# A change to a kernel

A Trainium2 kernel in Tile for eight cores. Each change is traced through the code before it is run; then its result is given, and at the end why.

## The inputs

From the reference program:

~~~python
kernel_name = 'mk_xattn_ffn_d1_seqx_r4_b990bf'
~~~

The reference program's inputs, by name, type and shape, before any split over the cores:

~~~text
x: bfloat16 [4, 512, 512]
ctx_2048: bfloat16 [4, 1024, 512]
L0_xattn_Wq: bfloat16 [512, 512]
L0_xattn_Wg: bfloat16 [512, 512]
L0_xattn_bg: bfloat16 [512]
L0_xattn_Wkv: bfloat16 [1024, 512]
L0_xattn_Wo: bfloat16 [512, 512]
L0_ffn_Wr: bfloat16 [512, 8]
L0_ffn_We: bfloat16 [8, 512, 512]
L0_ffn_be: bfloat16 [8, 512]
~~~

## The kernel

This version passes the check below.

~~~python
import contextlib
from concourse import bass, mybir
from concourse.libnrt import (
    PhysicalAddress,
    get_dma_mask_from_physical,
    logical_to_physical_core_id,
)
BF = mybir.dt.bfloat16
F32 = mybir.dt.float32
AF = mybir.ActivationFunctionType
ALU = mybir.AluOpType
WARM = 24
WARM2 = 6
EPS2_HI = 134.0 * 2.0**-26
def input_shard_spec():
    return {
        "x": (("core_a", "core_b"), "hbm", None),
        "ctx_2048": (("core_a", "core_b"), "hbm", None),
    }
def kernel(tc, ins, outs):
    ET = mybir.EngineType
    with tc.manual_schedule(engines={ET.PE, ET.Activation, ET.DVE, ET.SP, ET.Pool}):
        _body(tc, ins, outs)
def _body(tc, ins, outs):
    nc = tc.nc
    out = outs[0]
    x, ctx = ins["x"], ins["ctx_2048"]
    Wq, Wg, bg = ins["L0_xattn_Wq"], ins["L0_xattn_Wg"], ins["L0_xattn_bg"]
    Wkv, Wo = ins["L0_xattn_Wkv"], ins["L0_xattn_Wo"]
    Wr, We, be = ins["L0_ffn_Wr"], ins["L0_ffn_We"], ins["L0_ffn_be"]
    groups = [list(range(8))]
    with (
        tc.sbuf_pool(name="const", bufs=1) as cp,
        tc.sbuf_pool(name="work", bufs=2) as wp,
        tc.psum_pool(name="ps", bufs=4) as pp,
        contextlib.ExitStack() as es,
    ):
        def mm_tile(shape, name):
            return pp.tile(shape, F32, tag="mm", bufs=4, name=name)
        def tp_tile(shape, name, dt=BF):
            return pp.tile(shape, dt, tag="tp", bufs=2, name=name)
        wkT = cp.tile([128, 4, 512], BF, name="wkT")
        wvT = cp.tile([128, 4, 512], BF, name="wvT")
        wqT = cp.tile([128, 4, 512], BF, name="wqT")
        wgT = cp.tile([128, 4, 512], BF, name="wgT")
        xT = cp.tile([128, 4, 256], BF, name="xT")
        woT = cp.tile([128, 4, 512], BF, name="woT")
        ctxT = cp.tile([128, 4, 512], BF, name="ctxT")
        ctx_sb = cp.tile([128, 4, 512], BF, name="ctx_sb")
        x_sb = cp.tile([128, 2, 512], BF, name="x_sb")
        wo_sb = cp.tile([128, 4, 512], BF, name="wo_sb")
        we_sb = [cp.tile([128, 4, 512], BF, name=f"we_sb{e}") for e in range(8)]
        wr_sb = cp.tile([128, 4, 8], BF, name="wr_sb")
        be_sb = cp.tile([16, 512], BF, name="be_sb")
        bg4 = cp.tile([4, 128], BF, name="bg4")
        def rows(ap):
            return ap.rearrange("(j p) d -> p j d", p=128)
        def load_T(dst, src, r0, r1, d0=0):
            nc.sync.dma_start(out=dst[:, :, d0 : d0 + r1 - r0], in_=src[r0:r1, :], transpose=True)
        ctx_r = rows(ctx[0])
        nc.sync.dma_start(out=ctx_sb[:, 0:2, :], in_=ctx_r[:, 0:2, :])
        load_T(wkT, Wkv, 0, 256)
        load_T(wkT, Wkv, 256, 512, 256)
        nc.sync.dma_start(out=ctx_sb[:, 2:4, :], in_=ctx_r[:, 2:4, :])
        load_T(wvT, Wkv, 512, 1024)
        load_T(wqT, Wq, 0, 512)
        load_T(wgT, Wg, 0, 512)
        load_T(xT, x[0], 0, 256)
        load_T(woT, Wo, 0, 512)
        nc.sync.dma_start(out=wo_sb[:], in_=rows(Wo))
        def load_expert(e, after=None):
            ld = nc.sync.dma_start(out=we_sb[e][:], in_=rows(We[e]))
            if after is not None:
                tc.add_manual_dep(
                    ld.ins, after.ins.name,
                    mybir.DependencyInfo(mybir.DependencyClass.Sync, mybir.DependencyReason.DATA),
                    reason="the exchange goes first on the DMA engines")
        ident = cp.tile([128, 128], BF, name="ident")
        ones = cp.tile([128, 128], BF, name="ones")
        mhalf = cp.tile([128, 1], F32, name="mhalf")
        nc.vector.memset(ones[:], 1.0)
        nc.vector.memset(mhalf[:], -0.5)
        nc.gpsimd.affine_select(
            out=ident[:], in_=ones[:], compare_op=ALU.is_equal, fill=0.0, base=0,
            pattern=[[-1, 128]], channel_multiplier=1,
        )
        bd = cp.tile([128, 4, 128], BF, name="bd")
        ksc = cp.tile([128, 64], BF, name="ksc")
        nc.vector.memset(bd[:], 0.0)
        nc.vector.memset(ksc[:], 0.0)
        va = [cp.tile([128, 16, 33], BF, name=f"va{s}") for s in range(4)]
        for s in range(4):
            nc.gpsimd.memset(va[s][:, :, 32:33], 1.0)
        nmean_w = cp.tile([128, 128], BF, name="nmean_w")
        nc.vector.memset(nmean_w[:], -1.0 / 512.0)
        mean_w = cp.tile([128, 1], BF, name="mean_w")
        nc.vector.memset(mean_w[:], 1.0 / 512.0)
        wrx = cp.tile([128, 4, 18], BF, name="wrx")
        nc.vector.memset(wrx[:, :, 8:9], 1.0 / 512.0)
        nc.vector.memset(wrx[:, :, 17:18], 0.0)
        eps_parts = []
        for i, v in enumerate((EPS2_HI, 2e-6 - EPS2_HI)):
            ep_ = cp.tile([1, 32], BF, name=f"eps_part{i}")
            nc.vector.memset(ep_[:], v)
            eps_parts.append(ep_)
        nc.gpsimd.memset(be_sb[:], 0.0)
        nc.sync.dma_start(out=be_sb[0:8, :], in_=be[:, :])
        sel = cp.tile([16, 8, 128], BF, name="sel")
        nc.gpsimd.tensor_copy(out=sel[:], in_=ident[0:16, 8:16].unsqueeze(2).to_broadcast([16, 8, 128]))
        nc.gpsimd.dma_start(out=wr_sb[:], in_=rows(Wr))
        nc.gpsimd.dma_start(out=bg4[:], in_=bg.rearrange("(g p) -> g p", p=128))
        warm = mm_tile([128, 128], "warm")
        for _ in range(WARM):
            nc.tensor.matmul(warm[:], lhsT=ones[:], rhs=ones[:], start=True, stop=True)
        dve_pid = nc.vector.partition_id()
        def evac(eng, dst, src):
            if eng == "v":
                nc.vector.tensor_copy(out=dst, in_=src)
            else:
                nc.scalar.copy(out=dst, in_=src)
        def transpose_rows(src, dst, eng):
            ps = tp_tile([128, 4, 128], "tp_ps")
            for dt in range(4):
                nc.tensor.transpose(ps[:, dt, :], src[:, dt * 128 : dt * 128 + 128], ident[:])
            evac(eng, dst, ps[:])
        chunks = [(0, 0, 256), (0, 256, 256), (1, 0, 256), (1, 256, 128), (1, 384, 64), (1, 448, 64)]
        kva = cp.tile([128, 8, 132], BF, name="kva")
        allr = [cp.tile([128, 7, n], BF, name=f"allr{c}") for c, (t, f0, n) in enumerate(chunks)]
        kvpool = tc.psum_pool(name="kvpool", bufs=1)
        kp_ = kvpool.__enter__()
        kvps = kp_.tile([128, 4, 33], F32, name="kvps")
        def k_mm(s, kp=None, f0=0, n=512):
            kp = kp or mm_tile([128, 512], "kp")
            for dt in range(4):
                nc.tensor.matmul(
                    kp[:, f0 : f0 + n], lhsT=ctxT[:, dt, s * 128 : s * 128 + 128], rhs=wkT[:, dt, f0 : f0 + n],
                    start=dt == 0, stop=dt == 3)
            return kp
        def k_exp(kp):
            ek = wp.tile([128, 512], BF, name="ek")
            nc.scalar.activation(ek[:], kp[:], AF.Exp)
            return ek
        def k_ev(kp):
            return k_phi(kp, k_exp(kp))
        def k_phi(kp, ek):
            rk = wp.tile([128, 512], BF, name="rk")
            nc.vector.tensor_scalar(out=rk[:], in0=ek[:], scalar1=1.0, scalar2=None, op0=ALU.min)
            kf = wp.tile([128, 512], BF, name="kf", bufs=4)
            nc.vector.scalar_tensor_tensor(out=kf[:], in0=kp[:], scalar=0.0, in1=rk[:], op0=ALU.max, op1=ALU.add)
            return kf
        def v_tile(s):
            vp = mm_tile([128, 16, 32], "vp")
            for dt in range(4):
                nc.tensor.matmul(vp[:], lhsT=ctxT[:, dt, s * 128 : s * 128 + 128], rhs=wvT[:, dt, :], start=dt == 0, stop=dt == 3)
            nc.scalar.copy(out=va[s][:, :, 0:32], in_=vp[:])
        def kv_acc(s, kf):
            for g in range(4):
                for j in range(4):
                    h = 4 * g + j
                    nc.tensor.matmul(
                        kvps[32 * j : 32 * j + 32, g, :], lhsT=kf[:, h * 32 : h * 32 + 32], rhs=va[s][:, h, :],
                        start=(s == 0 and g == 0), stop=(s == 3), skip_group_check=True,
                    )
        def stats(src):
            st = wp.tile([128, 6], F32, name="bn_st")
            nc.vector.bn_stats(out=st[:], in_=src)
            mv = wp.tile([128, 2], F32, name="bn_mv")
            nc.vector.bn_aggr(out=mv[:], in_=st[:])
            return mv
        def rstd(mv):
            ve = wp.tile([128, 1], F32, name="bn_ve")
            nc.gpsimd.tensor_scalar_add(ve[:], mv[:, 1:2], 1e-5)
            rs = wp.tile([128, 1], F32, name="bn_rs")
            nc.gpsimd.tensor_tensor(out=rs[:], in0=ve[:], in1=mhalf[:], op=ALU.pow)
            return rs
        xns = []
        def normalize(t):
            xn = wp.tile([128, 512], BF, name="xn")
            nc.vector.tensor_scalar(out=xn[:], in0=x_sb[:, t, :], scalar1=mvs_x[t][:, 0:1], scalar2=rss_x[t][:], op0=ALU.subtract, op1=ALU.mult)
            xns.append(xn)
        transpose_rows(ctx_sb[:, 0, :], ctxT[:, :, 0:128], "v")
        transpose_rows(ctx_sb[:, 1, :], ctxT[:, :, 128:256], "a")
        nc.scalar.dma_start(out=x_sb[:], in_=rows(x[0]))
        for _ in range(WARM2):
            nc.tensor.matmul(warm[:], lhsT=ones[:], rhs=ones[:], start=True, stop=True)
        kp0 = k_mm(0, None, 0, 256)
        kp1 = k_mm(1, None, 0, 256)
        k_mm(0, kp0, 256, 256)
        ek0 = k_exp(kp0)
        transpose_rows(ctx_sb[:, 2, :], ctxT[:, :, 256:384], "v")
        transpose_rows(ctx_sb[:, 3, :], ctxT[:, :, 384:512], "v")
        k_mm(1, kp1, 256, 256)
        ek1 = k_exp(kp1)
        kf0 = k_phi(kp0, ek0)
        kp2 = k_mm(2)
        ek2 = k_exp(kp2)
        kf1 = k_phi(kp1, ek1)
        kp3 = k_mm(3)
        ek3 = k_exp(kp3)
        mvs_x, rss_x, nmx = [], [], []
        for t in range(2):
            mvs_x.append(stats(x_sb[:, t, :]))
            rss_x.append(rstd(mvs_x[t]))
            nm = wp.tile([128, 1], F32, name="nmx")
            nc.gpsimd.tensor_scalar(out=nm[:], in0=mvs_x[t][:, 0:1], scalar1=-1.0, scalar2=None, op0=ALU.mult)
            nmx.append(nm)
        kf2 = k_phi(kp2, ek2)
        v_tile(0)
        normalize(0)
        kf3 = k_phi(kp3, ek3)
        normalize(1)
        v_tile(1)
        kv_acc(0, kf0)
        cps = tp_tile([128, 8], "cps", F32)
        for dt in range(4):
            nc.tensor.matmul(cps[:], lhsT=nmean_w[:], rhs=wr_sb[:, dt, :], start=dt == 0, stop=dt == 3)
        wrc = wp.tile([128, 4, 8], F32, name="wrc")
        nc.vector.tensor_tensor(
            out=wrc[:], in0=wr_sb[:], in1=cps[:].unsqueeze(1).to_broadcast([128, 4, 8]), op=ALU.add)
        nc.vector.tensor_copy(out=wrx[:, :, 0:8], in_=wrc[:])
        nc.vector.tensor_tensor(out=wrx[:, :, 9:17], in0=wrc[:], in1=wrx[:, :, 0:8], op=ALU.subtract)
        bgT = cp.tile([128, 4], F32, name="bgT")
        bps = tp_tile([128, 4], "bps")
        nc.tensor.transpose(bps[:], bg4[:], ident[0:4, 0:4])
        nc.scalar.mul(bgT[:], bps[:], 0.5)
        xnT = cp.tile([128, 4, 256], BF, name="xnT")
        v_tile(2)
        kv_acc(1, kf1)
        transpose_rows(xns[0][:], xnT[:, :, 0:128], "v")
        transpose_rows(xns[1][:], xnT[:, :, 128:256], "v")
        xcs = []
        for t in range(2):
            xc = wp.tile([128, 512], BF, name="xc")
            nc.scalar.activation(xc[:], x_sb[:, t, :], AF.Identity, bias=nmx[t][:], scale=1.0)
            xcs.append(xc)
        v_tile(3)
        kv_acc(2, kf2)
        qf = cp.tile([128, 4, 256], BF, name="qf")
        th = cp.tile([128, 4, 256], BF, name="th")
        def q_proj(g2):
            qp = mm_tile([128, 2, 256], "qp")
            for gg in range(2):
                g = g2 * 2 + gg
                for dt in range(4):
                    nc.tensor.matmul(qp[:, gg, :], lhsT=wqT[:, dt, g * 128 : g * 128 + 128], rhs=xnT[:, dt, :], start=dt == 0, stop=dt == 3)
            return qp
        def q_exp(qp):
            eq = wp.tile([128, 2, 256], BF, name="eq")
            nc.scalar.activation(eq[:], qp[:], AF.Exp)
            return eq
        def q_phi(g2, qp, eq):
            rq = wp.tile([128, 2, 256], BF, name="rq")
            nc.vector.tensor_scalar(out=rq[:], in0=eq[:], scalar1=1.0, scalar2=None, op0=ALU.min)
            nc.vector.scalar_tensor_tensor(out=qf[:, 2 * g2 : 2 * g2 + 2, :], in0=qp[:], scalar=0.0, in1=rq[:], op0=ALU.max, op1=ALU.add)
        def g_mm(g2, ggs, gp=None):
            gp = gp or mm_tile([128, 2, 256], "gp")
            for gg in ggs:
                for dt in range(4):
                    nc.tensor.matmul(
                        gp[:, gg, :], lhsT=wgT[:, dt, (g2 * 2 + gg) * 128 : (g2 * 2 + gg) * 128 + 128], rhs=xnT[:, dt, :],
                        start=dt == 0, stop=dt == 3)
            return gp
        def g_tanh(g2, gp):
            for gg in range(2):
                g = g2 * 2 + gg
                nc.scalar.activation(th[:, g, :], gp[:, gg, :], AF.Tanh, bias=bgT[:, g : g + 1], scale=0.5)
        def g_proj(g2):
            g_tanh(g2, g_mm(g2, [0, 1]))
        woc = cp.tile([128, 4, 512], BF, name="woc")
        def center(g, eng):
            if eng == "a":
                nc.scalar.activation(woc[:, g, :], woT[:, g, :], AF.Identity, bias=ncm[:, g, :], scale=1.0)
            else:
                e = nc.vector if eng == "v" else nc.gpsimd
                e.tensor_scalar(out=woc[:, g, :], in0=woT[:, g, :], scalar1=ws[:, g, 8:9], scalar2=None, op0=ALU.subtract)
        qp0 = q_proj(0)
        eq0 = q_exp(qp0)
        kv_acc(3, kf3)
        kvc = cp.tile([128, 4, 33], BF, name="kvc")
        nc.vector.tensor_copy(out=kvc[:], in_=kvps[:])
        kvpool.__exit__(None, None, None)
        cc = es.enter_context(tc.collective(
            replica_groups=groups, shared_outs=[kva[:]] + [a[:] for a in allr], sems=1 + len(chunks)))
        inc = cc.remote_dma_broadcast_einops(
            kva[:], kvc[:].rearrange("p g e -> p (g e)"), remote_sem=cc.sems[0], repeat="R p f -> S p R f")
        cc.wait_inc(cc.sems[0], inc, acquire=[kva[:]])
        load_expert(0, cc.last_trigger)
        for e in range(1, 8):
            load_expert(e)
        qp1 = q_proj(1)
        eq1 = q_exp(qp1)
        q_phi(0, qp0, eq0)
        wms = tp_tile([128, 4, 18], "wms", F32)
        for g in range(4):
            for o in range(4):
                nc.tensor.matmul(
                    wms[:, g, :], lhsT=wo_sb[:, o, g * 128 : g * 128 + 128], rhs=wrx[:, o, :],
                    start=g == 0 and o == 0, stop=o == 3, skip_group_check=True)
        ws = cp.tile([128, 4, 9], F32, name="ws")
        wow = cp.tile([128, 4, 18], BF, name="wow")
        ncm = cp.tile([128, 4, 1], F32, name="ncm")
        nc.vector.tensor_reduce(
            out=ws[:], in_=wms[:].rearrange("p g (k c) -> p g c k", k=2), axis=mybir.AxisListType.X, op=ALU.add)
        nc.gpsimd.tensor_scalar(out=ncm[:], in0=ws[:, :, 8:9], scalar1=-1.0, scalar2=None, op0=ALU.mult)
        nc.gpsimd.tensor_copy(out=wow[:, :, 0:9], in_=ws[:])
        nc.gpsimd.tensor_tensor(out=wow[:, :, 9:18], in0=ws[:], in1=wow[:, :, 0:9], op=ALU.subtract)
        center(0, "p")
        center(1, "a")
        g_proj(0)
        q_phi(1, qp1, eq1)
        center(3, "p")
        kvs = cp.tile([128, 4, 33], BF, name="kvs")
        pair = (dve_pid // 2) * 2
        nc.vector.tensor_tensor(
            out=kvs[:].rearrange("p g e -> p (g e)"), in0=kva[:, bass.ds(pair, 1), :].rearrange("p o f -> p (o f)"),
            in1=kva[:, bass.ds(pair + 1, 1), :].rearrange("p o f -> p (o f)"), op=ALU.add)
        for j in range(4):
            p = slice(32 * j, 32 * j + 32)
            nc.vector.tensor_scalar(
                out=ksc[p, j : j + 61 : 20], in0=kvs[p, :, 32:33].rearrange("p g o -> p (g o)"),
                scalar1=2.0, scalar2=None, op0=ALU.mult)
        for j in range(4):
            p = slice(32 * j, 32 * j + 32)
            evac("v", bd[p, :, 32 * j : 32 * j + 32], kvs[p, :, 0:32])
        g_proj(1)
        oppool = tc.psum_pool(name="oppool", bufs=1)
        op_ = oppool.__enter__()
        ops = [op_.tile([128, 512], F32, name=f"op{t}") for t in range(2)]
        agT = [cp.tile([128, 4, 128], BF, name=f"agT{t}") for t in range(2)]
        dns = [tp_tile([128, 16], "dn", F32) for t in range(2)]
        for t in range(2):
            for i, ep_ in enumerate(eps_parts):
                nc.tensor.matmul(dns[t][:], lhsT=ones[0:1, :], rhs=ep_[:, 0:16], start=i == 0, stop=False)
        zx = [wp.tile([128, 512], BF, name=f"zx{t}") for t in range(2)]
        def recip_z(t):
            for g in range(4):
                nc.tensor.matmul(dns[t][:], lhsT=qf[:, g, t * 128 : t * 128 + 128], rhs=ksc[:, g * 16 : g * 16 + 16], start=False, stop=g == 3)
            zr = wp.tile([128, 16], BF, name="zr")
            with nc.allow_low_precision("z is a matmul operand"):
                nc.vector.reciprocal(out=zr[:], in_=dns[t][:])
            zrs.append(zr)
        def spread_z(t):
            (nc.vector.tensor_copy, nc.scalar.copy)[t](
                out=zx[t][:].rearrange("p (h e) -> p h e", e=32),
                in_=zrs[t][:].unsqueeze(2).to_broadcast([128, 16, 32]))
        zrs = []
        tgs = []
        def att_num(t):
            ts = slice(t * 128, t * 128 + 128)
            num = mm_tile([128, 4, 128], "num")
            for g in range(4):
                nc.tensor.matmul(num[:, g, :], lhsT=bd[:, g, :], rhs=qf[:, g, ts], start=True, stop=True)
            tg = wp.tile([128, 4, 128], F32, name="tg")
            for g in range(0, 4, 2):
                nc.vector.scalar_tensor_tensor(
                    out=tg[:, g : g + 2, :], in0=th[:, g : g + 2, ts], scalar=1.0, in1=num[:, g : g + 2, :], op0=ALU.add, op1=ALU.mult)
            tgs.append(tg)
        def att_z(t):
            zb = mm_tile([128, 4, 128], "zb")
            for g in range(4):
                nc.tensor.matmul(zb[:, g, :], lhsT=zx[t][:, g * 128 : g * 128 + 128], rhs=ident[:], start=True, stop=True)
            for g in range(0, 4, 2):
                nc.vector.tensor_tensor(
                    out=agT[t][:, g : g + 2, :], in0=tgs[t][:, g : g + 2, :], in1=zb[:, g : g + 2, :], op=ALU.mult)
        x2ps = [op[:].rearrange("p (o s) -> p o s", s=128) for op in ops]
        def x_part(t):
            for o in range(4):
                nc.tensor.matmul(
                    x2ps[t][:, o, :], lhsT=xcs[t][:, o * 128 : o * 128 + 128], rhs=ident[:],
                    start=o == 0, stop=False, skip_group_check=True)
        x2Ts, lgs, rss, lgps, sqs = {}, {}, {}, {}, {}
        def lg_x(t):
            lgps[t] = tp_tile([128, 18], "lg", F32)
            for dt in range(4):
                nc.tensor.matmul(
                    lgps[t][:], lhsT=xT[:, dt, t * 128 : t * 128 + 128], rhs=wrx[:, dt, :], start=dt == 0, stop=False)
        def lg_a(t):
            for g in range(4):
                nc.tensor.matmul(lgps[t][:], lhsT=agT[t][:, g, :], rhs=wow[:, g, :], start=False, stop=g == 3)
        def o_proj(t, eng):
            for h in range(2):
                for o in range(4):
                    for g in (2 * h, 2 * h + 1):
                        nc.tensor.matmul(
                            x2ps[t][:, o, :], lhsT=woc[:, g, o * 128 : o * 128 + 128], rhs=agT[t][:, g, :],
                            start=False, stop=g == 3, skip_group_check=True)
            x2T = wp.tile([128, 4, 128], BF, name="x2T")
            evac(eng, x2T[:], x2ps[t])
            x2Ts[t] = x2T
        def square(t):
            sq = wp.tile([128, 4, 128], BF, name="sq")
            nc.vector.tensor_tensor(out=sq[:], in0=x2Ts[t][:], in1=x2Ts[t][:], op=ALU.mult)
            sqs[t] = sq
        def var(t):
            vps = tp_tile([128, 1], "vps", F32)
            for o in range(4):
                nc.tensor.matmul(vps[:], lhsT=sqs[t][:, o, :], rhs=mean_w[:], start=o == 0, stop=o == 3)
            ve = wp.tile([128, 1], F32, name="bn_ve")
            nc.vector.tensor_scalar_add(ve[:], vps[:], 1e-5)
            rs = wp.tile([128, 1], F32, name="bn_rs")
            nc.gpsimd.tensor_tensor(out=rs[:], in0=ve[:], in1=mhalf[:], op=ALU.pow)
            rss[t] = rs
        def residual(t):
            for o in range(4):
                nc.tensor.matmul(
                    ops[t][:, o * 128 : o * 128 + 128], lhsT=x2Ts[t][:, o, :], rhs=ident[:],
                    start=o == 0, stop=False, skip_group_check=True)
        recip_z(0)
        recip_z(1)
        spread_z(0)
        spread_z(1)
        att_num(0)
        x_part(0)
        x_part(1)
        att_z(0)
        att_num(1)
        att_z(1)
        center(2, "a")
        lg_x(0)
        lg_x(1)
        gts, gbs = {}, {}
        def router(t):
            lg = wp.tile([128, 9], F32, name="lgs")
            nc.vector.tensor_reduce(
                out=lg[:], in_=lgps[t][:].rearrange("p (k c) -> p c k", k=2), axis=mybir.AxisListType.X, op=ALU.add)
            lgs[t] = lg
            lg = lgs[t][:, 0:8]
            m8 = wp.tile([128, 8], F32, name="m8")
            nc.vector.max(out=m8[:], in_=lg)
            lc = wp.tile([128, 8], F32, name="lc")
            nc.vector.tensor_scalar(out=lc[:], in0=lg, scalar1=m8[:, 0:1], scalar2=None, op0=ALU.subtract)
            yield
            nc.vector.memset(m8[:, 2:8], 3.0e38)
            mr = wp.tile([128, 8], F32, name="mr")
            nc.vector.match_replace(out=mr[:], in_to_replace=m8[:], in_values=lg, imm_value=-3.0e38)
            yield
            rs = rss[t]
            ex = wp.tile([128, 8], F32, name="ex")
            nc.scalar.activation(ex[:], lc[:], AF.Exp, scale=rs[:])
            yield
            ge = wp.tile([128, 8], F32, name="ge")
            sm = wp.tile([128, 1], F32, name="sm")
            nc.vector.scalar_tensor_tensor(out=ge[:], in0=mr[:], scalar=-2.9e38, in1=ex[:], op0=ALU.is_lt, op1=ALU.mult, accum_out=sm[:])
            rsm = wp.tile([128, 1], F32, name="rsm")
            nc.vector.reciprocal(out=rsm[:], in_=sm[:])
            g16 = wp.tile([128, 16], BF, name="g16")
            gt = wp.tile([128, 8], F32, name="gt")
            nc.vector.tensor_scalar(out=g16[:, 0:8], in0=ge[:], scalar1=rsm[:], scalar2=None, op0=ALU.mult)
            nc.vector.tensor_scalar(out=g16[:, 8:16], in0=ge[:], scalar1=rsm[:], scalar2=rs[:], op0=ALU.mult, op1=ALU.mult)
            if t == 0:
                nc.vector.tensor_scalar(out=gt[:], in0=ge[:], scalar1=rsm[:], scalar2=rs[:], op0=ALU.mult, op1=ALU.mult)
            gts[t], gbs[t] = gt, g16
            yield
        def gates_tr(t):
            gtp = tp_tile([16, 128], "gtp")
            nc.tensor.transpose(gtp[:], gbs[t][:], ident[:])
            gT = wp.tile([16, 128], BF, name="gT")
            nc.scalar.copy(out=gT[:], in_=gtp[:])
            gTs[t] = gT
        def bias_acc(t):
            nc.tensor.matmul(ops[t][:], lhsT=gTs[t][:], rhs=be_sb[:], start=False, stop=False, skip_group_check=True)
        gTs, gbcs, gxs = {}, [cp.tile([128, 8, 128], BF, name=f"gbc{t}") for t in range(2)], {}
        def spread(t, h):
            gp = tp_tile([128, 4, 128], "gbp", F32)
            for e in range(4):
                nc.tensor.matmul(gp[:, e, :], lhsT=sel[:, 4 * h + e, :], rhs=gTs[t][:], start=True, stop=True)
            nc.scalar.copy(out=gbcs[t][:, 4 * h : 4 * h + 4, :], in_=gp[:])
        def scale_in(t, e):
            gx = wp.tile([128, 4, 128], BF, name="gx", bufs=12)
            nc.vector.tensor_tensor(
                out=gx[:], in0=x2Ts[t][:], in1=gbcs[t][:, e, :].unsqueeze(1).to_broadcast([128, 4, 128]), op=ALU.mult)
            gxs[t, e] = gx
        def acc_mm(t, e, f0=0, n=512):
            for dt in range(4):
                nc.tensor.matmul(
                    ops[t][:, f0 : f0 + n], lhsT=gxs[t, e][:, dt, :], rhs=we_sb[e][:, dt, f0 : f0 + n],
                    start=False, stop=(e == 7 and dt == 3), skip_group_check=True)
        res = [cp.tile([128, n], BF, name=f"res{c}") for c, (t, f0, n) in enumerate(chunks)]
        chain = []
        def exp_mm(e, between=None):
            ep = mm_tile([128, 512], "ep")
            for dt in range(4):
                if dt == 2 and between is not None:
                    between()
                nc.tensor.matmul(ep[:], lhsT=x2Ts[0][:, dt, :], rhs=we_sb[e][:, dt, :], start=dt == 0, stop=dt == 3)
            return ep
        def exp_evac(e, ep):
            acc = wp.tile([128, 512], F32, name="acc", bufs=3)
            if e == 0:
                nc.vector.tensor_scalar(out=acc[:], in0=ep[:], scalar1=gts[0][:, 0:1], scalar2=None, op0=ALU.mult)
            else:
                nc.vector.scalar_tensor_tensor(
                    out=acc[:], in0=ep[:], scalar=gts[0][:, e : e + 1], in1=chain[-1][:], op0=ALU.mult, op1=ALU.add)
            chain.append(acc)
        o_proj(0, "a")
        lg_a(0)
        r0, r1 = router(0), router(1)
        next(r0)
        next(r0)
        square(0)
        o_proj(1, "a")
        lg_a(1)
        next(r1)
        ep0 = exp_mm(0, lambda: var(0))
        square(1)
        next(r1)
        next(r0)
        residual(0)
        var(1)
        next(r0)
        ep1 = exp_mm(1)
        gates_tr(0)
        next(r1)
        residual(1)
        exp_evac(0, ep0)
        next(r1)
        ep2 = exp_mm(2)
        bias_acc(0)
        spread(0, 1)
        exp_evac(1, ep1)
        gates_tr(1)
        ep3 = exp_mm(3)
        scale_in(0, 4)
        scale_in(0, 5)
        bias_acc(1)
        spread(1, 0)
        scale_in(0, 6)
        scale_in(0, 7)
        exp_evac(2, ep2)
        acc_mm(0, 4)
        spread(1, 1)
        acc1 = wp.tile([128, 256], F32, name="acc1")
        nc.scalar.activation(acc1[:], ops[1][:, 256:512], AF.Identity, bias=lgs[1][:, 8:9], scale=1.0)
        exp_evac(3, ep3)
        acc_mm(0, 5)
        acc_mm(0, 6)
        acc_mm(0, 7)
        for e in range(4):
            scale_in(1, e)
        for c in range(2):
            f = slice(256 * c, 256 * c + 256)
            nc.vector.scalar_tensor_tensor(
                out=res[c][:], in0=ops[0][:, f], scalar=lgs[0][:, 8:9], in1=chain[-1][:, f], op0=ALU.add, op1=ALU.add)
        for e in range(4, 8):
            scale_in(1, e)
        for e in range(8):
            acc_mm(1, e, 0, 256)
        nc.vector.tensor_scalar(out=res[2][:], in0=ops[1][:, 0:256], scalar1=lgs[1][:, 8:9], scalar2=None, op0=ALU.add)
        for c in range(3, len(chunks)):
            _, f0, n = chunks[c]
            ep = mm_tile([128, n], "epl")
            for e in range(8):
                for dt in range(4):
                    nc.tensor.matmul(
                        ep[:], lhsT=gxs[1, e][:, dt, :], rhs=we_sb[e][:, dt, f0 : f0 + n],
                        start=(e == 0 and dt == 0), stop=(e == 7 and dt == 3))
            nc.vector.tensor_tensor(out=res[c][:], in0=ep[:], in1=acc1[:, f0 - 256 : f0 - 256 + n], op=ALU.add)
        for arm in tc.SwitchCoreId([mybir.EngineType.Pool], n=512):
            rank = arm.logical % 8
            root = logical_to_physical_core_id(arm.logical - rank, arm.node_id_4, trn_type="TRN2")
            pa = PhysicalAddress.from_phys(root, node_id=arm.node_id_4)
            if rank:
                mask = get_dma_mask_from_physical(arm.pa.phys, root)
                for c in range(len(chunks)):
                    cc.remote_dma(allr[c][:, rank - 1, :], res[c][:], remote_sem=cc.sems[1 + c],
                                  pid=pa.pnc, routing_id=pa.rid, dma_engine_mask=mask)
            else:
                cc.wait_entry_barrier(synchronizes=[a[:] for a in allr])
                masks = [
                    get_dma_mask_from_physical(
                        logical_to_physical_core_id(arm.logical + r, arm.node_id_4, trn_type="TRN2"), root)
                    for r in range(1, 8)
                ]
                tot = sum(bin(m).count("1") for m in masks)
                for c in range(len(chunks)):
                    cc.wait_inc(cc.sems[1 + c], tot, acquire=[allr[c][:]])
        es.close()
        o_r = out.rearrange("b (h t p) f -> p (b h) t f", h=2, t=2, p=128)
        pid = nc.partition_id()
        with tc.If(pid == 0):
            for c, (t, f0, n) in enumerate(chunks):
                nc.sync.dma_start(out=o_r[:, 0, t, f0 : f0 + n], in_=res[c][:])
                nc.sync.dma_start(out=o_r[:, 1:8, t, f0 : f0 + n], in_=allr[c][:])
        oppool.__exit__(None, None, None)
~~~

## The check

Each version is built for the chip and then run in the instruction-level simulator with its race detector on. The run must end, and the outputs must be finite and agree with the reference within bounds. A version can fail by a data race, a semaphore race, a deadlock, NaN or inf, wrong values, a read of memory that it has not written, or a refusal by the build. The simulator fills memory that was never written with NaN and refuses most reads of bytes that still belong to an earlier tile. Tile gives a tile its slot at its first write; tiles of one tag take their slots in the order in which the code first writes them, while other ready work may be reordered; a deadlock over slots is found when the kernel is built.

## Change 1, to the kernel above

~~~diff
--- before.py
+++ after.py
@@ -11,7 +11,6 @@
 ALU = mybir.AluOpType
 WARM = 24
 WARM2 = 6
-EPS2_HI = 134.0 * 2.0**-26
 def input_shard_spec():
     return {
         "x": (("core_a", "core_b"), "hbm", None),
@@ -63,9 +62,9 @@
         load_T(wkT, Wkv, 256, 512, 256)
         nc.sync.dma_start(out=ctx_sb[:, 2:4, :], in_=ctx_r[:, 2:4, :])
         load_T(wvT, Wkv, 512, 1024)
+        load_T(xT, x[0], 0, 256)
         load_T(wqT, Wq, 0, 512)
         load_T(wgT, Wg, 0, 512)
-        load_T(xT, x[0], 0, 256)
         load_T(woT, Wo, 0, 512)
         nc.sync.dma_start(out=wo_sb[:], in_=rows(Wo))
         def load_expert(e, after=None):
@@ -84,10 +83,14 @@
             out=ident[:], in_=ones[:], compare_op=ALU.is_equal, fill=0.0, base=0,
             pattern=[[-1, 128]], channel_multiplier=1,
         )
+        mask = cp.tile([128, 128], BF, name="mask")
+        nc.vector.memset(mask[:], 0.0)
+        for j in range(4):
+            nc.vector.memset(mask[32 * j : 32 * j + 32, 32 * j : 32 * j + 32], 1.0)
         bd = cp.tile([128, 4, 128], BF, name="bd")
-        ksc = cp.tile([128, 64], BF, name="ksc")
-        nc.vector.memset(bd[:], 0.0)
-        nc.vector.memset(ksc[:], 0.0)
+        ksb = cp.tile([128, 4, 128], BF, name="ksb")
+        eps2 = cp.tile([128, 1], F32, name="eps2")
+        nc.vector.memset(eps2[:], 2e-6)
         va = [cp.tile([128, 16, 33], BF, name=f"va{s}") for s in range(4)]
         for s in range(4):
             nc.gpsimd.memset(va[s][:, :, 32:33], 1.0)
@@ -98,17 +101,13 @@
         wrx = cp.tile([128, 4, 18], BF, name="wrx")
         nc.vector.memset(wrx[:, :, 8:9], 1.0 / 512.0)
         nc.vector.memset(wrx[:, :, 17:18], 0.0)
-        eps_parts = []
-        for i, v in enumerate((EPS2_HI, 2e-6 - EPS2_HI)):
-            ep_ = cp.tile([1, 32], BF, name=f"eps_part{i}")
-            nc.vector.memset(ep_[:], v)
-            eps_parts.append(ep_)
         nc.gpsimd.memset(be_sb[:], 0.0)
         nc.sync.dma_start(out=be_sb[0:8, :], in_=be[:, :])
+        nc.gpsimd.dma_start(out=wr_sb[:], in_=rows(Wr))
+        nc.gpsimd.dma_start(out=bg4[:], in_=bg.rearrange("(g p) -> g p", p=128))
+        nc.gpsimd.dma_start(out=x_sb[:], in_=rows(x[0]))
         sel = cp.tile([16, 8, 128], BF, name="sel")
         nc.gpsimd.tensor_copy(out=sel[:], in_=ident[0:16, 8:16].unsqueeze(2).to_broadcast([16, 8, 128]))
-        nc.gpsimd.dma_start(out=wr_sb[:], in_=rows(Wr))
-        nc.gpsimd.dma_start(out=bg4[:], in_=bg.rearrange("(g p) -> g p", p=128))
         warm = mm_tile([128, 128], "warm")
         for _ in range(WARM):
             nc.tensor.matmul(warm[:], lhsT=ones[:], rhs=ones[:], start=True, stop=True)
@@ -161,26 +160,43 @@
                         kvps[32 * j : 32 * j + 32, g, :], lhsT=kf[:, h * 32 : h * 32 + 32], rhs=va[s][:, h, :],
                         start=(s == 0 and g == 0), stop=(s == 3), skip_group_check=True,
                     )
-        def stats(src):
+        mv = cp.tile([128, 2, 2], F32, name="mv")
+        mr3 = cp.tile([128, 2, 3], BF, name="mr3")
+        xcT = cp.tile([128, 4, 256], BF, name="xcT")
+        xnT = cp.tile([128, 4, 256], BF, name="xnT")
+        def stats(t):
             st = wp.tile([128, 6], F32, name="bn_st")
-            nc.vector.bn_stats(out=st[:], in_=src)
-            mv = wp.tile([128, 2], F32, name="bn_mv")
-            nc.vector.bn_aggr(out=mv[:], in_=st[:])
-            return mv
-        def rstd(mv):
-            ve = wp.tile([128, 1], F32, name="bn_ve")
-            nc.gpsimd.tensor_scalar_add(ve[:], mv[:, 1:2], 1e-5)
-            rs = wp.tile([128, 1], F32, name="bn_rs")
-            nc.gpsimd.tensor_tensor(out=rs[:], in0=ve[:], in1=mhalf[:], op=ALU.pow)
-            return rs
-        xns = []
-        def normalize(t):
-            xn = wp.tile([128, 512], BF, name="xn")
-            nc.vector.tensor_scalar(out=xn[:], in0=x_sb[:, t, :], scalar1=mvs_x[t][:, 0:1], scalar2=rss_x[t][:], op0=ALU.subtract, op1=ALU.mult)
-            xns.append(xn)
+            nc.vector.bn_stats(out=st[:], in_=x_sb[:, t, :])
+            nc.vector.bn_aggr(out=mv[:, t, :], in_=st[:])
+        def mean_rstd():
+            nc.gpsimd.tensor_copy(out=mr3[:, :, 0:1], in_=mv[:, :, 0:1])
+            nc.gpsimd.tensor_tensor(out=mr3[:, :, 1:2], in0=mv[:, :, 0:1], in1=mr3[:, :, 0:1], op=ALU.subtract)
+            ve = wp.tile([128, 2, 1], F32, name="bn_ve2")
+            nc.gpsimd.tensor_scalar_add(ve[:], mv[:, :, 1:2], 1e-5)
+            with nc.allow_low_precision("rstd is a matmul operand"):
+                nc.gpsimd.tensor_tensor(
+                    out=mr3[:, :, 2:3], in0=ve[:], in1=mhalf[:].unsqueeze(1).to_broadcast([128, 2, 1]), op=ALU.pow)
+        def spread_stats():
+            dm = wp.tile([128, 6, 128], BF, name="dm")
+            nc.vector.tensor_tensor(
+                out=dm[:], in0=ident[:].unsqueeze(1).to_broadcast([128, 6, 128]),
+                in1=mr3[:].rearrange("p t k -> p (t k)").unsqueeze(2).to_broadcast([128, 6, 128]), op=ALU.mult)
+            sp = tp_tile([128, 2, 2, 128], "sp", F32)
+            for t in range(2):
+                for i in range(2):
+                    nc.tensor.matmul(sp[:, t, 0, :], lhsT=ones[:], rhs=dm[:, 3 * t + i, :], start=i == 0, stop=i == 1)
+                nc.tensor.matmul(sp[:, t, 1, :], lhsT=ones[:], rhs=dm[:, 3 * t + 2, :], start=True, stop=True)
+            rb = wp.tile([128, 2, 128], BF, name="rb")
+            nc.scalar.copy(out=rb[:], in_=sp[:, :, 1, :])
+            return sp, rb
+        def normalize(t, sp, rb):
+            ts = slice(t * 128, t * 128 + 128)
+            nc.vector.tensor_tensor(
+                out=xcT[:, :, ts], in0=xT[:, :, ts], in1=sp[:, t, 0, :].unsqueeze(1).to_broadcast([128, 4, 128]), op=ALU.subtract)
+            nc.vector.tensor_tensor(
+                out=xnT[:, :, ts], in0=xcT[:, :, ts], in1=rb[:, t, :].unsqueeze(1).to_broadcast([128, 4, 128]), op=ALU.mult)
         transpose_rows(ctx_sb[:, 0, :], ctxT[:, :, 0:128], "v")
         transpose_rows(ctx_sb[:, 1, :], ctxT[:, :, 128:256], "a")
-        nc.scalar.dma_start(out=x_sb[:], in_=rows(x[0]))
         for _ in range(WARM2):
             nc.tensor.matmul(warm[:], lhsT=ones[:], rhs=ones[:], start=True, stop=True)
         kp0 = k_mm(0, None, 0, 256)
@@ -192,25 +208,30 @@
         k_mm(1, kp1, 256, 256)
         ek1 = k_exp(kp1)
         kf0 = k_phi(kp0, ek0)
+        stats(0)
         kp2 = k_mm(2)
         ek2 = k_exp(kp2)
         kf1 = k_phi(kp1, ek1)
+        stats(1)
+        mean_rstd()
         kp3 = k_mm(3)
         ek3 = k_exp(kp3)
-        mvs_x, rss_x, nmx = [], [], []
-        for t in range(2):
-            mvs_x.append(stats(x_sb[:, t, :]))
-            rss_x.append(rstd(mvs_x[t]))
-            nm = wp.tile([128, 1], F32, name="nmx")
-            nc.gpsimd.tensor_scalar(out=nm[:], in0=mvs_x[t][:, 0:1], scalar1=-1.0, scalar2=None, op0=ALU.mult)
-            nmx.append(nm)
         kf2 = k_phi(kp2, ek2)
         v_tile(0)
-        normalize(0)
         kf3 = k_phi(kp3, ek3)
-        normalize(1)
         v_tile(1)
         kv_acc(0, kf0)
+        bgT = cp.tile([128, 4], F32, name="bgT")
+        bps = tp_tile([128, 4], "bps")
+        nc.tensor.transpose(bps[:], bg4[:], ident[0:4, 0:4])
+        nc.scalar.mul(bgT[:], bps[:], 0.5)
+        v_tile(2)
+        kv_acc(1, kf1)
+        sp, rb = spread_stats()
+        normalize(0, sp, rb)
+        normalize(1, sp, rb)
+        v_tile(3)
+        kv_acc(2, kf2)
         cps = tp_tile([128, 8], "cps", F32)
         for dt in range(4):
             nc.tensor.matmul(cps[:], lhsT=nmean_w[:], rhs=wr_sb[:, dt, :], start=dt == 0, stop=dt == 3)
@@ -219,27 +240,11 @@
             out=wrc[:], in0=wr_sb[:], in1=cps[:].unsqueeze(1).to_broadcast([128, 4, 8]), op=ALU.add)
         nc.vector.tensor_copy(out=wrx[:, :, 0:8], in_=wrc[:])
         nc.vector.tensor_tensor(out=wrx[:, :, 9:17], in0=wrc[:], in1=wrx[:, :, 0:8], op=ALU.subtract)
-        bgT = cp.tile([128, 4], F32, name="bgT")
-        bps = tp_tile([128, 4], "bps")
-        nc.tensor.transpose(bps[:], bg4[:], ident[0:4, 0:4])
-        nc.scalar.mul(bgT[:], bps[:], 0.5)
-        xnT = cp.tile([128, 4, 256], BF, name="xnT")
-        v_tile(2)
-        kv_acc(1, kf1)
-        transpose_rows(xns[0][:], xnT[:, :, 0:128], "v")
-        transpose_rows(xns[1][:], xnT[:, :, 128:256], "v")
-        xcs = []
-        for t in range(2):
-            xc = wp.tile([128, 512], BF, name="xc")
-            nc.scalar.activation(xc[:], x_sb[:, t, :], AF.Identity, bias=nmx[t][:], scale=1.0)
-            xcs.append(xc)
-        v_tile(3)
-        kv_acc(2, kf2)
         qf = cp.tile([128, 4, 256], BF, name="qf")
         th = cp.tile([128, 4, 256], BF, name="th")
-        def q_proj(g2):
-            qp = mm_tile([128, 2, 256], "qp")
-            for gg in range(2):
+        def q_mm(g2, ggs, qp=None):
+            qp = qp or mm_tile([128, 2, 256], "qp")
+            for gg in ggs:
                 g = g2 * 2 + gg
                 for dt in range(4):
                     nc.tensor.matmul(qp[:, gg, :], lhsT=wqT[:, dt, g * 128 : g * 128 + 128], rhs=xnT[:, dt, :], start=dt == 0, stop=dt == 3)
@@ -260,12 +265,8 @@
                         gp[:, gg, :], lhsT=wgT[:, dt, (g2 * 2 + gg) * 128 : (g2 * 2 + gg) * 128 + 128], rhs=xnT[:, dt, :],
                         start=dt == 0, stop=dt == 3)
             return gp
-        def g_tanh(g2, gp):
-            for gg in range(2):
-                g = g2 * 2 + gg
-                nc.scalar.activation(th[:, g, :], gp[:, gg, :], AF.Tanh, bias=bgT[:, g : g + 1], scale=0.5)
-        def g_proj(g2):
-            g_tanh(g2, g_mm(g2, [0, 1]))
+        def g_tanh(g, gp):
+            nc.scalar.activation(th[:, g, :], gp[:, g % 2, :], AF.Tanh, bias=bgT[:, g : g + 1], scale=0.5)
         woc = cp.tile([128, 4, 512], BF, name="woc")
         def center(g, eng):
             if eng == "a":
@@ -273,8 +274,7 @@
             else:
                 e = nc.vector if eng == "v" else nc.gpsimd
                 e.tensor_scalar(out=woc[:, g, :], in0=woT[:, g, :], scalar1=ws[:, g, 8:9], scalar2=None, op0=ALU.subtract)
-        qp0 = q_proj(0)
-        eq0 = q_exp(qp0)
+        qp0 = q_mm(0, [0])
         kv_acc(3, kf3)
         kvc = cp.tile([128, 4, 33], BF, name="kvc")
         nc.vector.tensor_copy(out=kvc[:], in_=kvps[:])
@@ -287,7 +287,9 @@
         load_expert(0, cc.last_trigger)
         for e in range(1, 8):
             load_expert(e)
-        qp1 = q_proj(1)
+        q_mm(0, [1], qp0)
+        eq0 = q_exp(qp0)
+        qp1 = q_mm(1, [0, 1])
         eq1 = q_exp(qp1)
         q_phi(0, qp0, eq0)
         wms = tp_tile([128, 4, 18], "wms", F32)
@@ -306,7 +308,10 @@
         nc.gpsimd.tensor_tensor(out=wow[:, :, 9:18], in0=ws[:], in1=wow[:, :, 0:9], op=ALU.subtract)
         center(0, "p")
         center(1, "a")
-        g_proj(0)
+        gp0 = g_mm(0, [0, 1])
+        g_tanh(0, gp0)
+        g_tanh(1, gp0)
+        gp1 = g_mm(1, [0])
         q_phi(1, qp1, eq1)
         center(3, "p")
         kvs = cp.tile([128, 4, 33], BF, name="kvs")
@@ -314,60 +319,34 @@
         nc.vector.tensor_tensor(
             out=kvs[:].rearrange("p g e -> p (g e)"), in0=kva[:, bass.ds(pair, 1), :].rearrange("p o f -> p (o f)"),
             in1=kva[:, bass.ds(pair + 1, 1), :].rearrange("p o f -> p (o f)"), op=ALU.add)
-        for j in range(4):
-            p = slice(32 * j, 32 * j + 32)
-            nc.vector.tensor_scalar(
-                out=ksc[p, j : j + 61 : 20], in0=kvs[p, :, 32:33].rearrange("p g o -> p (g o)"),
-                scalar1=2.0, scalar2=None, op0=ALU.mult)
+        nc.vector.scalar_tensor_tensor(
+            out=ksb[:], in0=kvs[:, :, 32:33].to_broadcast([128, 4, 128]), scalar=2.0,
+            in1=mask[:].unsqueeze(1).to_broadcast([128, 4, 128]), op0=ALU.mult, op1=ALU.mult)
         for j in range(4):
             p = slice(32 * j, 32 * j + 32)
             evac("v", bd[p, :, 32 * j : 32 * j + 32], kvs[p, :, 0:32])
-        g_proj(1)
         oppool = tc.psum_pool(name="oppool", bufs=1)
         op_ = oppool.__enter__()
         ops = [op_.tile([128, 512], F32, name=f"op{t}") for t in range(2)]
-        agT = [cp.tile([128, 4, 128], BF, name=f"agT{t}") for t in range(2)]
-        dns = [tp_tile([128, 16], "dn", F32) for t in range(2)]
-        for t in range(2):
-            for i, ep_ in enumerate(eps_parts):
-                nc.tensor.matmul(dns[t][:], lhsT=ones[0:1, :], rhs=ep_[:, 0:16], start=i == 0, stop=False)
-        zx = [wp.tile([128, 512], BF, name=f"zx{t}") for t in range(2)]
-        def recip_z(t):
-            for g in range(4):
-                nc.tensor.matmul(dns[t][:], lhsT=qf[:, g, t * 128 : t * 128 + 128], rhs=ksc[:, g * 16 : g * 16 + 16], start=False, stop=g == 3)
-            zr = wp.tile([128, 16], BF, name="zr")
-            with nc.allow_low_precision("z is a matmul operand"):
-                nc.vector.reciprocal(out=zr[:], in_=dns[t][:])
-            zrs.append(zr)
-        def spread_z(t):
-            (nc.vector.tensor_copy, nc.scalar.copy)[t](
-                out=zx[t][:].rearrange("p (h e) -> p h e", e=32),
-                in_=zrs[t][:].unsqueeze(2).to_broadcast([128, 16, 32]))
-        zrs = []
-        tgs = []
-        def att_num(t):
-            ts = slice(t * 128, t * 128 + 128)
-            num = mm_tile([128, 4, 128], "num")
-            for g in range(4):
-                nc.tensor.matmul(num[:, g, :], lhsT=bd[:, g, :], rhs=qf[:, g, ts], start=True, stop=True)
-            tg = wp.tile([128, 4, 128], F32, name="tg")
-            for g in range(0, 4, 2):
-                nc.vector.scalar_tensor_tensor(
-                    out=tg[:, g : g + 2, :], in0=th[:, g : g + 2, ts], scalar=1.0, in1=num[:, g : g + 2, :], op0=ALU.add, op1=ALU.mult)
-            tgs.append(tg)
-        def att_z(t):
-            zb = mm_tile([128, 4, 128], "zb")
-            for g in range(4):
-                nc.tensor.matmul(zb[:, g, :], lhsT=zx[t][:, g * 128 : g * 128 + 128], rhs=ident[:], start=True, stop=True)
-            for g in range(0, 4, 2):
-                nc.vector.tensor_tensor(
-                    out=agT[t][:, g : g + 2, :], in0=tgs[t][:, g : g + 2, :], in1=zb[:, g : g + 2, :], op=ALU.mult)
+        agT = cp.tile([128, 4, 256], BF, name="agT")
+        def att_mm(w, h, name):
+            ps = mm_tile([128, 2, 256], name)
+            for gg in range(2):
+                nc.tensor.matmul(ps[:, gg, :], lhsT=w[:, 2 * h + gg, :], rhs=qf[:, 2 * h + gg, :], start=True, stop=True)
+            return ps
+        def att_den(h):
+            ps = att_mm(ksb, h, "den")
+            den = wp.tile([128, 2, 256], F32, name="den_sb")
+            nc.scalar.activation(den[:], ps[:], AF.Identity, bias=eps2[:], scale=1.0)
+            return den
+        def att_div(num, den):
+            az = wp.tile([128, 2, 256], BF, name="az")
+            nc.vector.tensor_tensor(out=az[:], in0=num[:], in1=den[:], op=ALU.divide)
+            return az
+        def att_gate(h, az):
+            nc.vector.scalar_tensor_tensor(
+                out=agT[:, 2 * h : 2 * h + 2, :], in0=th[:, 2 * h : 2 * h + 2, :], scalar=1.0, in1=az[:], op0=ALU.add, op1=ALU.mult)
         x2ps = [op[:].rearrange("p (o s) -> p o s", s=128) for op in ops]
-        def x_part(t):
-            for o in range(4):
-                nc.tensor.matmul(
-                    x2ps[t][:, o, :], lhsT=xcs[t][:, o * 128 : o * 128 + 128], rhs=ident[:],
-                    start=o == 0, stop=False, skip_group_check=True)
         x2Ts, lgs, rss, lgps, sqs = {}, {}, {}, {}, {}
         def lg_x(t):
             lgps[t] = tp_tile([128, 18], "lg", F32)
@@ -376,20 +355,20 @@
                     lgps[t][:], lhsT=xT[:, dt, t * 128 : t * 128 + 128], rhs=wrx[:, dt, :], start=dt == 0, stop=False)
         def lg_a(t):
             for g in range(4):
-                nc.tensor.matmul(lgps[t][:], lhsT=agT[t][:, g, :], rhs=wow[:, g, :], start=False, stop=g == 3)
-        def o_proj(t, eng):
-            for h in range(2):
-                for o in range(4):
-                    for g in (2 * h, 2 * h + 1):
-                        nc.tensor.matmul(
-                            x2ps[t][:, o, :], lhsT=woc[:, g, o * 128 : o * 128 + 128], rhs=agT[t][:, g, :],
-                            start=False, stop=g == 3, skip_group_check=True)
+                nc.tensor.matmul(lgps[t][:], lhsT=agT[:, g, t * 128 : t * 128 + 128], rhs=wow[:, g, :], start=False, stop=g == 3)
+        def o_proj(t, h):
+            for o in range(4):
+                for g in (2 * h, 2 * h + 1):
+                    nc.tensor.matmul(
+                        x2ps[t][:, o, :], lhsT=woc[:, g, o * 128 : o * 128 + 128], rhs=agT[:, g, t * 128 : t * 128 + 128],
+                        start=g == 0 and o == 0, stop=g == 3, skip_group_check=True)
+        def add_x(t):
             x2T = wp.tile([128, 4, 128], BF, name="x2T")
-            evac(eng, x2T[:], x2ps[t])
+            nc.vector.tensor_tensor(out=x2T[:], in0=x2ps[t], in1=xcT[:, :, t * 128 : t * 128 + 128], op=ALU.add)
             x2Ts[t] = x2T
         def square(t):
             sq = wp.tile([128, 4, 128], BF, name="sq")
-            nc.vector.tensor_tensor(out=sq[:], in0=x2Ts[t][:], in1=x2Ts[t][:], op=ALU.mult)
+            nc.scalar.activation(sq[:], x2Ts[t][:], AF.Square)
             sqs[t] = sq
         def var(t):
             vps = tp_tile([128, 1], "vps", F32)
@@ -405,19 +384,22 @@
                 nc.tensor.matmul(
                     ops[t][:, o * 128 : o * 128 + 128], lhsT=x2Ts[t][:, o, :], rhs=ident[:],
                     start=o == 0, stop=False, skip_group_check=True)
-        recip_z(0)
-        recip_z(1)
-        spread_z(0)
-        spread_z(1)
-        att_num(0)
-        x_part(0)
-        x_part(1)
-        att_z(0)
-        att_num(1)
-        att_z(1)
+        den0 = att_den(0)
+        num0 = att_mm(bd, 0, "num")
+        az0 = att_div(num0, den0)
+        g_tanh(2, gp1)
+        den1 = att_den(1)
+        num1 = att_mm(bd, 1, "num")
+        att_gate(0, az0)
+        g_mm(1, [1], gp1)
+        az1 = att_div(num1, den1)
         center(2, "a")
+        g_tanh(3, gp1)
         lg_x(0)
         lg_x(1)
+        o_proj(0, 0)
+        o_proj(1, 0)
+        att_gate(1, az1)
         gts, gbs = {}, {}
         def router(t):
             lg = wp.tile([128, 9], F32, name="lgs")
@@ -492,13 +474,15 @@
                 nc.vector.scalar_tensor_tensor(
                     out=acc[:], in0=ep[:], scalar=gts[0][:, e : e + 1], in1=chain[-1][:], op0=ALU.mult, op1=ALU.add)
             chain.append(acc)
-        o_proj(0, "a")
+        o_proj(0, 1)
+        add_x(0)
         lg_a(0)
         r0, r1 = router(0), router(1)
         next(r0)
         next(r0)
         square(0)
-        o_proj(1, "a")
+        o_proj(1, 1)
+        add_x(1)
         lg_a(1)
         next(r1)
         ep0 = exp_mm(0, lambda: var(0))
~~~

### Trace

1. The hunks, in order.
   - `EPS2_HI` and `eps_parts` go. `eps2` [128,1] F32 is added, set to 2e-6.
   - `load_T(xT, ...)` moves ahead of `wqT` and `wgT` on the sync queue.
   - `mask` [128,128] BF is added: zeroed, then four 32x32 diagonal blocks set to 1.0. `ksc` becomes `ksb` [128,4,128]. The lines `memset(bd[:], 0.0)` and `memset(ksc[:], 0.0)` go.
   - The `wr_sb` and `bg4` loads move up, and the `x_sb` load moves from the scalar to the gpsimd queue.
   - Row normalization becomes `mv`, `mr3`, `dm`, PSUM `sp` (tag "tp"), `rb`, `xcT`, `xnT`.
   - `q_proj` splits into `q_mm`; `g_proj` splits into `g_mm` and per-g `g_tanh`.
   - `ksb` is one masked product. `dns`, `zx` and `zb` become `att_mm`, `att_den`, `att_div`, `att_gate` (tag "mm"). `agT` is one tile [128,4,256].
   - `x_part` goes; `add_x` adds `xcT`. `o_proj` takes a half h. `square` moves to ScalarE.

2. Does `x_sb` still have its writer before `stats(0)`? `nc.gpsimd.dma_start(out=x_sb[:], in_=rows(x[0]))` stands above it, and no cast is involved. Tile tracks the DMA write against the `bn_stats` read. `mv[:, t, :]` is written for t=0 and t=1 before `mean_rstd()` reads both, so this place closes.

3. The statistics. `mr3` [128,2,3] holds mean high, mean low and rstd. Flattened, index 3t+k gives 0,1,2 for t=0 and 3,4,5 for t=1. `dm[p, i, n]` is ident[p,n] times mr3[p,i], so `ones.T @ dm` puts token n's value in column n on every partition. For t=0 the matmuls use dm 0 and 1 accumulated, then dm 2; for t=1 they use 3 and 4, then 5. `sp` is 2*2*128*4 = 2048 bytes, one bank. Each group is finished before the next start in that bank, so clearing the bits loses no partial sum. In `normalize`, `in1=sp[...]` is the only PSUM input; the other is `xT` in SBUF. The Trainium skill's PSUM page allows VectorE one tensor input from PSUM, which this keeps. GpSimd's new instructions read `mv`, `ve`, `mhalf` and `mr3`, all SBUF.

4. Slots of tag "mm", four banks: do they cycle? First writes run qp0, qp1, gp0, gp1, then den0, num0, den1, num1. qp0 is freed by `q_phi(0, qp0, eq0)`, qp1 by `q_phi(1, qp1, eq1)`, gp0 by `g_tanh(1, gp0)`. None of these waits on a later matmul. gp1 stays live, since `g_mm(1, [1], gp1)` comes after num1 on PE. At num1 the live tiles are gp1, num0 and den1. den0's bank is released by its ScalarE activation, so a free slot arrives without gp1 having to end. Slots come from a free pool, so num1 can take den0's bank. No cycle shows. Banks overall: 4 mm + 2 tp + 2 oppool = 8, with kvpool exited earlier.

5. Tag "tp", two banks: bps, sp, cps, wms, lg0, lg1. bps ends at `nc.scalar.mul`, sp at `normalize(1, sp, rb)`, cps at the `wrc` add, wms at the reduce into `ws`. lg0 and lg1 hold both banks until `router(t)` reads them. Between them and that point the diff puts no other tp tile: `var(0)` comes after `next(r0)` and only needs lg0's bank. The stop for lg0 is `lg_a(0)`, on PE before it. No hold-up is visible.

6. The denominator operand. `ksb[:]` is written over its whole [128,4,128] shape by one `scalar_tensor_tensor` from `kvs` and `mask`. `mask` is fully zeroed before its four blocks are set at partitions 0, 32, 64 and 96. So `ksb` has an exact zero off the diagonal and needs no memset.

7. The numerator operand. Is `bd` also fully written? Its writers after the change are only `evac("v", bd[p, :, 32 * j : 32 * j + 32], kvs[p, :, 0:32])`. For j=0 that is partitions 0-31, columns 0-31 of each g; for j=1, partitions 32-63, columns 32-63; for j=3, partitions 96-127, columns 96-127. Per g this is 4*32*32 = 4096 of 16384 elements. The other 12288 were filled before only by `nc.vector.memset(bd[:], 0.0)`, which the diff deletes along with the `ksc` memset.

8. Does something else cover those bytes? `mask` is multiplied only into `ksb`. `bd` comes from the bufs=1 pool `cp` under its own name, so it takes no earlier tile's contents; the off-diagonal bytes are unwritten. No other added line names `bd` as an output.

9. Are they read? `att_mm(bd, 0, "num")` issues `lhsT=w[:, 2 * h + gg, :]` for gg=0 and 1: all 128 partitions and all 128 columns of bd[:,0,:] and bd[:,1,:]. Column 0, for example, contracts partitions 0-127, of which 32-127 were never written. Every output column contracts 96 unwritten rows. With NaN fill, `num0` is NaN everywhere; `att_div` carries it to `az0`, `att_gate` to `agT`, and `o_proj` to the result. h=1 repeats this with g=2 and 3. The read is met at num0, before any NaN reaches an output.

10. Remaining places. `att_div` takes `num` from PSUM and `den` from SBUF F32: legal. `eps2` as bias is [128,1]. `o_proj(t, 0)` starts the bank with `start=g == 0 and o == 0`; o=1..3 find their bits clear and overwrite, and h=1 adds later. `add_x` reads one PSUM and one SBUF operand. `g_mm(1, [1], gp1)` clears the bits of gp1's bank only after its first half is complete, and data is kept. woc 0 and 1 are written before `o_proj(0, 0)`, and `center(2, "a")` and `center(3, "p")` precede h=1. `agT` halves are gated before the `o_proj` halves that read them. The collective and its semaphore lines are untouched.

11. Weighing. The slot order around gp1 is the only other uneasy place, and den0's early release closes it. The missing initialization of `bd` is certain on every schedule, on every core. It should be met first as a read of never-written SBUF by the num0 matmul, with NaN in the outputs as its consequence.

Verdict before the run: it reads memory that it has not written, or goes out of bounds (chance of passing: 3 in 100).

### Result

The version read memory that it had not written, or went out of bounds.

~~~text
concourse.bass_interp.WorkerFailure: Worker process crashed during simulation: 1 (exit code 1), 2 (exit code 1), 3 (exit code 1), 4 (exit code 1), 5 (exit code 1), 6 (exit code 1), 7 (exit code 1), 8 (exit code 1)
Worker 1 raised RuntimeError: Attempt to read data for sbuf tensor bd_148 (id: 31) accessed memory that's partially uninitialized
(The other workers' errors are in this exception's `raised`, and on stderr.)
~~~

## Trying a fix

Steps 7 to 9 of the trace already found this fault: the message's tensor `bd_148` is the tile `bd`, partially uninitialized because the change deleted its memset, and workers 1 to 8 all stop on it. A repair has to supply zeros off the diagonal blocks; `ksb` needs none.

~~~diff
--- before.py
+++ after.py
@@ -89,4 +89,5 @@
             nc.vector.memset(mask[32 * j : 32 * j + 32, 32 * j : 32 * j + 32], 1.0)
         bd = cp.tile([128, 4, 128], BF, name="bd")
+        nc.vector.memset(bd[:], 0.0)
         ksb = cp.tile([128, 4, 128], BF, name="ksb")
         eps2 = cp.tile([128, 1], F32, name="eps2")
~~~

The memset fills all of `bd` before the four `evac` writes and the num matmuls, so every byte that `att_mm(bd, ...)` reads is written, with zeros off the diagonal blocks. It takes no new space. The remaining risk is a second fault past num0 that the crash hid: wrong values from the bfloat16 statistics or router, or a slot problem. The build already passed, which speaks against a slot deadlock. Chance of passing: 88 in 100.

The patched version stopped with an error in the simulator.

~~~text
concourse.bass_interp.WorkerFailure: Worker process crashed during simulation: 1 (exit code 1), 2 (exit code 1), 3 (exit code 1), 4 (exit code 1), 5 (exit code 1), 6 (exit code 1), 7 (exit code 1)
Worker 1 raised NotImplementedError: DVE TensorTensor wait:S[Activation_88]>=17 out=[dt.bfloat16@az_537_set:[[512, 128], [1, 512]]] in=[dt.float32@num_534_set:[[512, 128], [1, 512]], dt.float32@den_sb_532_set:[[512, 128], [1, 512]]] op=AluOpType.divide  update:S[DVE_88]++1 layer=timed_kernel: divide has no VectorE implementation on trn2 (neuron-cc rejects it); use GpSimd
(The other workers' errors are in this exception's `raised`, and on stderr.)
~~~

### A second try, on top of the first

The first try's fault is gone: no message about `bd_148` remains, and the run now reaches a second fault that it hid. Worker 1 stops at a DVE TensorTensor with output `az_537_set` and inputs `num_534_set` and `den_sb_532_set`, op `AluOpType.divide`, which has no VectorE implementation on trn2. The change's line in `att_div`, `op=ALU.divide`, issues it after the den matmuls, the Identity activation into `den_sb` and the num matmuls. The message proposes GpSimd, but `num` is a PSUM tile, and the Trainium skill's PSUM page gives GpSimd no access to PSUM. A repair can form the quotient from operations that VectorE has: a float32 reciprocal of `den`, then a product with `num`. The two calls of `att_div` share this one body, and no other printed line uses divide.

~~~diff
--- before.py
+++ after.py
@@ -343,5 +343,7 @@
         def att_div(num, den):
             az = wp.tile([128, 2, 256], BF, name="az")
-            nc.vector.tensor_tensor(out=az[:], in0=num[:], in1=den[:], op=ALU.divide)
+            rden = wp.tile([128, 2, 256], F32, name="rden")
+            nc.vector.reciprocal(out=rden[:], in_=den[:])
+            nc.vector.tensor_tensor(out=az[:], in0=num[:], in1=rden[:], op=ALU.mult)
             return az
         def att_gate(h, az):
~~~

Both operations already run on VectorE elsewhere in the kernel, and the product has one PSUM and one SBUF input. `rden` is float32, so only `az` rounds to bfloat16, as before. Two buffers of 2048 bytes per partition are added, and the printed tiles leave room for them. No wait on a later matmul arises. What remains is a further fault past `az`: values near the bounds, since the rstd is rounded to bfloat16, or an unsupported form. Chance of passing: 86 in 100.

The patched version passed the check.

The pass confirms both repairs together, in the simulator and not on a chip. The zeros of `bd` cure the first fault, and the reciprocal and product cure the second. Given up is the single division per half, for one more VectorE instruction and the tile `rden`. The first cause says "workers 1 to 8 all stop on it", but only Worker 1's error is printed; the other seven are shown as crashed, without their reasons.

## Why change 1 failed

The first rule is the check's own: a version can fail by a read of memory that it has not written, as it does here when a plain matmul reads `bd`. Before the change `nc.vector.memset(bd[:], 0.0)` protected the matmuls that load `bd` whole. The zeros are arithmetic operands: each column of `bd[:, g, :]` has 96 off-diagonal rows that must contribute nothing. The masked denominator path does not supply them.

The second rule comes from the simulator's message: an elementwise divide has no VectorE form on trn2. The older code kept to the rule with a `reciprocal` of `dns` and a later `ALU.mult`. `att_div` replaced that pair with one division. Moving it to GpSimd would not do while `num` is in PSUM.

A chip would be harmed by the missing zeros too, by the code: whatever SBUF held there would be multiplied by `qf` and summed into every numerator. Not run on a chip.

The trace in hindsight. The forecast was right about the first fault. Step 7 decided it by listing the writers of `bd` after the deletion; steps 8 and 9 hold on the missing cover and the whole read. Step 6 correctly clears `ksb`, which is written whole.

Step 10 is wrong where it calls `att_div` "legal": it checked where the operands lie and not whether VectorE has the operation. The first run stopped at `bd` and hid this; the second run showed it.

The patched version's pass bears out steps 4 and 5: no slot deadlock was found with the "mm" and "tp" orders as traced. Where step 9 says "output column", read a column of `bd`, which as part of `lhsT` becomes an output partition.

To carry over. When a change removes a memset while replacing one of two block-diagonal operands, check each buffer the memsets covered: an operand still filled only in its diagonal blocks needs its zeros before a matmul reads it whole. For each new instruction, check that its engine has the operation, as well as where its operands lie.
